# A change to a kernel

A Trainium2 kernel in Tile for eight cores. Each change is traced through the code before it is run; then its result is given, and at the end why.

## The kernel

This version passes the check below. Parts that the changes do not touch are left out, as marked.

~~~python
import numpy as np
import concourse.bass as bass
from concourse import mybir
from concourse.dve_ops import TENSOR_ADD_SAT
F = mybir.dt.float32
R = mybir.dt.float32r
B = mybir.dt.bfloat16
H = mybir.dt.float16
AF = mybir.ActivationFunctionType
OP = mybir.AluOpType
AX = mybir.AxisListType
PSUM = bass.MemoryType.PSUM
NEG = -30000.0
def input_shard_spec():
    ax = ("core_a", "core_b", "hbm")
    return {"x": (ax, None, None), "cond_2048": (ax, None)}
# ... lines 17 to 23 stand in the diff
    bdm = ((p // 16)[:, None] == np.arange(8)[None]).astype(np.float32)
    q = p % 32
    c0 = np.where(np.arange(32)[None] > q[:, None], NEG, 0.0)
# ... lines 27 to 33 stand in the diff
        o += a.shape[1]
    return np.concatenate([a for _, a in parts], 1).astype(np.float32), off
def kernel(tc, ins, outs):
    nc = tc.nc
    V, S, G, T, D = nc.vector, nc.scalar, nc.gpsimd, nc.tensor, nc.sync
# ... lines 39 to 41 left out
    x = ins["x"]
    tab_np, toff = _tables()
    tab_d = nc.inline_tensor(tab_np, name="tabs")
    import contextlib
    es = contextlib.ExitStack()
# ... lines 47 to 54 stand in the diff
            i = ring[0] % ring[1]
# ... lines 56 to 63 stand in the diff
            def advance(self):
                cur[0], self.end = self, self.ready
                self.done = next(self.gen, "end") == "end"
                self.ready = self.end
                cur[0] = None
        cur, clk = [None], {"T": 0.0, "S": 0.0, "G": 0.0, "V": 0.0}
        def spend(e, us):
            g = cur[0]
            clk[e] = max(clk[e], g.ready if g else 0.0) + us
            if g:
                g.end = max(g.end, clk[e] + 0.12)
        class Engine:
            def __init__(self, e, eng, fixed, each):
                self.__dict__.update(e=e, eng=eng, fixed=fixed, each=each)
            def __getattr__(self, name):
                fn = getattr(self.eng, name)
                def call(*a, **k):
                    o = a[1] if name == "tensor_reduce" else k["out"] if "out" in k else a[0]
                    n = int(np.prod(o.shape[1:]))
# ... lines 83 to 88 stand in the diff
                        us += 0.35
                    spend(self.e, us)
                    return fn(*a, **k)
                return call
        dma_S, dma_G = S, G
        T, S = Engine("T", nc.tensor, 0, 0), Engine("S", nc.scalar, 0.14, 0.0007)
        V, G = Engine("V", nc.vector, 0.07, 0.00105), Engine("G", nc.gpsimd, 0.15, 0.0019)
        def par(*gens):
            gens = list(gens)
            while gens:
                for g in list(gens):
                    if next(g, "end") == "end":
                        gens.remove(g)
                yield
        def chain(*gens):
            for g in gens:
                yield from g
        es.enter_context(nc.allow_non_contiguous_dma("small parameter columns"))
# ... lines 107 to 109 left out
        tab = cst.tile([128, tab_np.shape[1]], F, name="tab")
        D.dma_start(out=tab[:], in_=tab_d[:])
        winT = cst.tile([128, 2, 1024], B, name="winT", tag="winT")
        for i in range(2):
            D.dma_start(out=winT[:, i, :], in_=c_("W_in")[:, i * 128:(i + 1) * 128], transpose=True)
        xbt = cst.tile([128, 4, 256], B, name="xbt", tag="xbt")
        dma_S.dma_start(out=xbt[:], in_=x.rearrange("b t d -> (b t) d").rearrange("(n p) d -> p n d", p=128))
        wc_b = cst.tile([128, 4, 4], B, name="wc_b")
        dma_S.dma_start(out=wc_b[:], in_=c_("W_conv").rearrange("(n p) o k -> p n (o k)", p=128))
        temb = cst.tile([8, 512], B, name="temb")
        dma_S.dma_start(out=temb[:], in_=ins["cond_2048"][:, :])
        bcr = cst.tile([1, 512], B, name="bcr")
        dma_S.dma_start(out=bcr[:], in_=c_("b_conv").rearrange("(o n) -> o n", o=1))
        lnrow = cst.tile([128, 2, 512], B, name="lnrow")
        D.dma_start(out=lnrow[:, 0, :], in_=c_("ln_g")[:].partition_broadcast(128))
        D.dma_start(out=lnrow[:, 1, :], in_=c_("ln_b")[:].partition_broadcast(128))
        wxT_b = cst.tile([128, 4, 48], B, name="wxT_b")
        dmaT(wxT_b, c_("W_xproj"), 4)
        wxdt = cst.tile([16, 512], B, name="wxdt", tag="wxdt")
        dma_G.dma_start(out=wxdt[:], in_=c_("W_xproj")[32:48, :])
        wdtT = cst.tile([16, 16], B, name="wdtT")
        dma_G.dma_start(out=wdtT[:], in_=c_("W_dt").rearrange("a b -> b a"))
        prow = cst.tile([128, 4, 16], B, name="prow")
        for i, ap in enumerate((c_("b_dt"), c_("A_log"), f_("qn_w"), f_("kn_w"))):
            (dma_G if i < 2 else D).dma_start(out=prow[:, i, :], in_=ap[:].partition_broadcast(128))
        pcol = cst.tile([128, 8], B, name="pcol")
        for o, n, ap in ((0, 4, c_("D")), (4, 2, f_("n1_w")), (6, 2, f_("n2_w"))):
            D.dma_start(out=pcol[:, o:o + n], in_=ap.rearrange("(n p) -> p n", p=128))
        WT, wbf = {}, {}
        warm = cst.tile([128, 512], B, name="warm")
        ss0 = cst.tile([128, 8], B, name="ss0")
        identB = cst.tile([128, 128], B, name="identB")
        tb = lambda n: tab[:, toff[n][0]:toff[n][0] + toff[n][1]]
# ... lines 143 to 164 stand in the diff
        repf = cst.tile([128, 4], F, name="repf")
        nA = cst.tile([128, 1], F, name="nA")
        identH = cst.tile([128, 128], H, name="identH")
        negH = cst.tile([128, 128], H, name="negH")
        wqs = cst.tile([128, 1], F, name="wqs")
        diagD = cst.tile([128, 4, 128], R, name="diagD")
        pcf = cst.tile([128, 8], F, name="pcf")
        n1, n2 = pcf[:, 4:6], pcf[:, 6:8]
        WT["W_out"] = cst.tile([128, 4, 256], R, name="R_W_out")
        WT["wqk"] = cst.tile([128, 2, 512], R, name="R_wqk")
        WT["wo"] = cst.tile([128, 2, 256], R, name="R_wo")
        WT["gate"] = cst.tile([128, 2, 4], R, name="R_gate")
# ... lines 177 to 180 left out
        oute = cst.tile([128, 2, 2, 256], B, name="oute")
        Mt, cps, ys = {}, {}, {}
        VPs = [None, None]
        def loads2():
            def loadT(ap, rows, cols, name, tag=None):
                t = cst.tile([128, cols // 128, rows], B, name="T_" + name, tag=tag or "T_" + name)
                dmaT(t, ap, cols // 128)
                return t
            wbf["W_out"] = loadT(c_("W_out"), 256, 512, "W_out_b", tag="xbt")
            wqkb = wbf["wqk"] = cst.tile([128, 2, 512], B, name="wqkb")
            for s_, n in enumerate(("wq", "wk")):
# ... lines 192 to 195 left out
            gTb = wbf["gate"] = cst.tile([128, 2, 4], B, name="gTb")
            for i in range(2):
                D.dma_start(out=gTb[:, i, :], in_=f_("gate_w")[:, i * 128:(i + 1) * 128].rearrange("e p -> p e"))
            xres = wbf["xres"] = cst.tile([128, 4, 256], B, name="xres")
# ... lines 200 to 202 left out
            for n, r, cc in (("e2_l1", 512, 256), ("e3_down", 256, 256), ("e2_l2", 512, 512), ("e3_up", 512, 256),
                             ("e2_l3", 512, 512), ("e0_up", 512, 256), ("e3_out", 256, 512),
                             ("e1_w1", 512, 256), ("e1_w2", 512, 256), ("e0_down", 256, 512), ("e2_l4", 256, 512),
                             ("e1_down", 256, 512)):
                WT[n] = loadT(f_(n), r, cc, n)
# ... lines 208 to 214 stand in the diff
            G.memset(eps[:, 0:1], 1e-5)
# ... lines 216 to 225 stand in the diff
                T.matmul(w[:], warm[:, 0:128], warm[:], start=True, stop=True)
        def diag_conv():
            V.tensor_copy(wc[:], wc_b[:])
            for j in range(4):
                for k in range(4):
                    if j % 2:
                        G.tensor_scalar(diagW[:, j, k, :], identF, wc[:, j, k:k + 1], 0.0, op0=OP.mult, op1=OP.add)
# ... lines 233 to 239 stand in the diff
            for d in range(2):
                ps = W4(B)
                for n in range(4):
                    T.transpose(ps[:, n * 128:(n + 1) * 128], xbt[:, n, d * 128:(d + 1) * 128], identB[:])
# ... lines 244 to 259 stand in the diff
            V.tensor_tensor(repm[:, 0:2], prow[:, 0:2], tb("dmask").unsqueeze(1).to_broadcast([128, 2, 16]), op=OP.mult)
            V.tensor_reduce(repf[:, 0:2], repm[:, 0:2], axis=AX.X, op=OP.add)
            S.activation(nA[:], repf[:, 1:2], AF.Tanh)
            V.tensor_scalar(nA[:], nA[:], -0.01, None, op0=OP.mult)
            V.tensor_copy(wxT[:, :, 0:32], wxT_b[:, :, 0:32])
            ps = W4()
            for j in range(4):
                T.matmul(ps[:, j * 16:(j + 1) * 16], wxdt[:, j * 128:(j + 1) * 128], wdtT[:], start=True, stop=True)
            V.tensor_copy(wxT[:, :, 32:48], ps[:, 0:64].rearrange("p (j k) -> p j k", j=4))
# ... lines 269 to 275 stand in the diff
        def prep(c):
            first = c == 0
            ps = W4()
# ... lines 279 to 286 stand in the diff
            xc = wk.tile([128, 512], F, name="xc", tag="p2k", bufs=3)
            mv = wk.tile([128, 2], F, name="mv", bufs=2)
            rs = wk.tile([128, 2], F, name="rs", bufs=2)
            if first:
# ... lines 291 to 312 left out
            if first:
                V.scalar_tensor_tensor(z[:], xc[:], mv[:, 0:1], lnrow[:, 0, :], op0=OP.subtract, op1=OP.mult)
                V.scalar_tensor_tensor(xn[:, c, :], z[:], rs[:, 0:1], lnrow[:, 1, :], op0=OP.mult, op1=OP.add)
            else:
# ... lines 317 to 319 left out
                S.activation(z[:], xc[:], AF.Identity, scale=rs[:, 0:1], bias=mr[:])
                yield
                G.tensor_tensor(z[:], z[:], lnrow[:, 0, :], op=OP.mult)
                G.tensor_tensor(xn[:, c, :], z[:], lnrow[:, 1, :], op=OP.add)
# ... lines 324 to 327 left out
            xnf = xn[:, c, :].bitcast(F)
# ... lines 329 to 335 left out
            for j in range(4):
                T.transpose(ps[:, j * 128:(j + 1) * 128], xnf[:, j * 128:(j + 1) * 128], identF)
            yield
            (V.tensor_copy if first else S.copy)(xnT[:].rearrange("p j t -> p (j t)"), ps[:])
# ... lines 340 to 348 left out
            E = wk.tile([128, 3, 8, 16], R, name="E")
            (V if first else G).tensor_tensor(E[:], dbl[:].rearrange("p (q d) -> p q d", q=3).unsqueeze(2).to_broadcast([128, 3, 8, 16]),
                                              tb("bmask").unsqueeze(1).unsqueeze(3).to_broadcast([128, 3, 8, 16]), op=OP.mult)
# ... lines 352 to 354 left out
            for q in range(3):
                T.matmul(ps[:, q * 16:(q + 1) * 16], E[:, q].rearrange("p b d -> p (b d)"), selF[:], start=True, stop=True)
            yield
            th = wk.tile([128, 16], F, name="th", bufs=2)
# ... lines 359 to 365 stand in the diff
            if c < 2:
                src, E2 = ps, V
                yield
                V.tensor_scalar(ad[:], th[:], nA[:], 1.0, op0=OP.mult, op1=OP.add)
            else:
                src, E2 = bc, G
                S.copy(bc[:, 0:32], ps[:, 0:32])
                S.activation(ad[:], th[:], AF.Identity, scale=nA[:], bias=one[:])
# ... lines 374 to 376 left out
                                 op0=OP.mult, op1=OP.add)
            if c > 1:
                yield
            V.reciprocal(rP[:], P_all[:, sl])
# ... lines 381 to 388 stand in the diff
            E2.tensor_scalar(nL_all[:, sl], rP[:], -10.0, 0.0, op0=OP.mult, op1=OP.add)
            yield
# ... lines 391 to 450 stand in the diff
            yg = wk.tile([128, 512], F, name="yg", tag="s2k", bufs=SB)
            if c < 3:
                yc = wk.tile([128, 512], F, name="yc", tag="s2k", bufs=SB)
                S.copy(yc[:], ys[c][:])
                yield
                G.tensor_tensor(yg[:], yc[:], sg[:, c, :], op=OP.mult)
                yield
            else:
                V.tensor_tensor(yg[:], ys[c][:], sg[:, c, :], op=OP.mult)
            yield
            ps = W4()
# ... lines 462 to 471 stand in the diff
                G.tensor_scalar(diagD[:, j, :], identF, pcf[:, j:j + 1], 0.0, op0=OP.mult, op1=OP.add)
            yield
            G.tensor_copy(hm[:].rearrange("p g i q -> p (g i) q"), tb("bdm").unsqueeze(2).to_broadcast([128, 8, 32]))
            yield
            G.tensor_copy(cm[0][:].rearrange("p (g k) -> p g k", k=32), tb("c0").unsqueeze(1).to_broadcast([128, 16, 32]))
            yield
            G.tensor_copy(cm[1][:].rearrange("p (g k) -> p g k", k=64), tb("c1").unsqueeze(1).to_broadcast([128, 8, 64]))
            yield
        def late_consts2():
            S.copy(identH[:], identF)
            S.mul(negH[:], identF, -1.0)
            yield
            G.tensor_tensor(repm[:, 2:4], prow[:, 2:4], tb("dmask").unsqueeze(1).to_broadcast([128, 2, 16]), op=OP.mult)
            yield
            V.tensor_reduce(repf[:, 2:4], repm[:, 2:4], axis=AX.X, op=OP.add)
            V.tensor_tensor(wqs[:], repf[:, 2:3], repf[:, 3:4], op=OP.mult)
            V.tensor_scalar(wqs[:], wqs[:], 0.25, None, op0=OP.mult)
            yield
            S.copy(WT["W_out"][:].rearrange("p a b -> p (a b)"), wbf["W_out"][:].rearrange("p a b -> p (a b)"))
            yield
            S.copy(WT["wqk"][:].rearrange("p a b -> p (a b)"), wbf["wqk"][:].rearrange("p a b -> p (a b)"))
            yield
            S.copy(WT["wo"][:].rearrange("p a b -> p (a b)"), wbf["wo"][:].rearrange("p a b -> p (a b)"))
            G.tensor_copy(WT["gate"][:], wbf["gate"][:])
            yield
# ... lines 497 to 513 left out
        def post(h, tail):
            K = 32 * (h + 1)
            NG = 512 // K
            yT = yT2[h]
            tsl = slice(h * 32, h * 32 + 32)
            flip = [0]
            def cp(dst, src, scale=None, eng=None):
                if eng is None:
                    flip[0] ^= 1
                    eng = "V" if tail and flip[0] else "S"
                if eng == "V":
                    if scale is None:
                        V.tensor_copy(dst, src)
                    else:
                        V.tensor_scalar(dst, src, scale, None, op0=OP.mult)
                elif scale is None:
                    S.copy(dst, src)
                else:
                    S.activation(dst, src, AF.Copy, scale=scale)
# ... lines 533 to 552 left out
            for bg in range(2):
                if tail and bg:
                    V.tensor_scalar(hh[:, bg, :], x1[:, bg, :], ss[:, bg, 2:3], None, op0=OP.mult)
                else:
                    S.activation(hh[:, bg, :], x1[:, bg, :], AF.Copy, scale=ss[:, bg, 2:3])
            after_exp(S.activation(dummy[:, 0:1], hh[:, 0, 0:1], AF.Sqrt, scale=0.0, bias=one[:]))
            yield
            ps = W4()
            for d in range(2):
                for bg in range(2):
                    T.transpose(ps[:, (d * 2 + bg) * 128:(d * 2 + bg + 1) * 128], hh[:, bg, d * 128:(d + 1) * 128], identF)
            yield
            yield
            hT = wk.tile([128, 2, 256], R, name="hT", tag="rT", bufs=2)
            for d in range(2):
                cp(hT[:, d, :], ps[:, d * 256:(d + 1) * 256], scale=n1[:, d:d + 1])
            yield
            def qkpath():
                qkp = []
                ssq = wk.tile([128, 2, 32], F, name="ssq", bufs=2)
                for bg in range(2):
# ... lines 574 to 576 left out
                    qkp.append(ps)
                    yield
                sqs = []
                for bg in range(2):
                    sq2 = wk.tile([128, 512], F, name="sq2", tag="s2k", bufs=SB)
                    S.activation(sq2[:], qkp[bg][:], AF.Square)
                    sqs.append(sq2)
# ... lines 584 to 587 left out
                S.activation(ssq[:], ssq[:], AF.Sqrt, scale=1.0 / 16, bias=eps[:, 1:2])
                S.activation(dummy[:, 1:2], ssq[:, 0, 0:1], AF.Exp, scale=0.0)
# ... lines 590 to 595 left out
                else:
                    qks = []
                    for bg in range(2):
                        q_ = wk.tile([128, 512], F, name="qks", tag="s2k", bufs=SB)
                        S.copy(q_[:], qkp[bg][:])
                        qks.append(q_)
                    yield
                for bg in range(2):
                    (V if tail else G).tensor_tensor(qn[:, bg, :].rearrange("p (h d) -> p h d", d=16),
                                    qks[bg][:].rearrange("p (h d) -> p h d", d=16),
                                    ssq[:, bg, :].unsqueeze(2).to_broadcast([128, 32, 16]), op=OP.mult)
# ... lines 607 to 616 left out
                cp(qT[:].rearrange("p f t -> p (f t)"), ps[:, 0:512], scale=wqs[:], eng="S")
# ... lines 618 to 621 left out
                for hg in range(4):
                    qv = qT[:, hg // 2, :].rearrange("p (b q) -> p b q", q=32)
                    if not tail and hg % 2:
                        for i in range(4):
                            S.activation(qe[:, hg, :, i, :], qv, AF.Copy, scale=tb("bdm")[:, (hg % 2) * 4 + i:(hg % 2) * 4 + i + 1])
                    else:
                        (V if tail else G).tensor_tensor(
                            qe[:, hg], qv.unsqueeze(2).to_broadcast([128, 8, 4, 32]),
                            hm[:, hg % 2].unsqueeze(1).to_broadcast([128, 8, 4, 32]), op=OP.mult)
                    yield
            VP0, VP1 = VPs
            def vpath():
# ... lines 634 to 638 left out
                psv = [W4() for _ in range(h + 1)]
                for b in range(8):
                    for g in range(nrep):
                        for d in range(2):
                            if h == 0:
                                T.matmul(psv[0][g * 32:(g + 1) * 32, b * 64:(b + 1) * 64], hH[:, d, b, 0:32], WT["wv"][:, d, g * 64:(g + 1) * 64],
                                         start=(b == 0 and d == 0), stop=(b == 7 and d == 1), tile_position=(0, g * 32), skip_group_check=True)
                            else:
                                T.matmul(psv[b // 4][g * 64:(g + 1) * 64, (b % 4) * 128:(b % 4 + 1) * 128], hH[:, d, b, 0:64],
                                         WT["wv"][:, d, :].rearrange("k (p g f) -> k p g f", p=2, g=2)[:, :, g, :],
                                         start=(b % 4 == 0 and d == 0), stop=(b % 4 == 3 and d == 1), tile_position=(0, g * 64), skip_group_check=True)
# ... lines 650 to 660 left out
            qe = cst.tile([128, 4, 8, 4, 32], H, name="qe", tag="win")
            yield from par(qkpath(), vpath())
            nb = NG // 4
            AT = cst.tile([128, 16 * (h + 1) // 2, 128], H, name="AT" + str(h), tag="winT")
            def scores(b0):
                sp = W4()
                T.matmul(sp[:], identH[:], cm[h][:], start=True, stop=False, skip_group_check=True)
                for bl in range(nb):
                    for hg in range(4):
                        gi = bl * 4 + hg
                        T.matmul(sp[:, gi * K:(gi + 1) * K], qe[:, hg, b0 + bl].rearrange("p i q -> p (i q)"),
                                 kT[:, hg // 2, b0 + bl, 0:K], start=False, stop=False, skip_group_check=True)
# ... lines 673 to 677 left out
                T.matmul(sp[:], negH[:], mx[:, 0:NG].unsqueeze(2).to_broadcast([128, NG, K]), start=False, stop=True, skip_group_check=True)
                yield
                A = wk.tile([128, 512], H, name="A", bufs=2)
                last_exp[0] = S.activation(A[:], sp[:], AF.Exp)
                if b0 == 3 * nb:
                    last_exp[0] = S.activation(dummy[:, 2:3], A[:, 0:1], AF.Gelu, scale=0.0)
# ... lines 684 to 691 left out
            yield from par(scores(0), chain(skip(SK), scores(nb)))
            if h:
                yield from par(scores(2 * nb), chain(skip(SK), scores(3 * nb)))
            hoT = wk.tile([128, 2, 256], R, name="hoT", tag="rT", bufs=2)
            pst = W4()
            def pvs(bg):
                ao = W4()
                for bl in range(4):
                    b = bg * 4 + bl
                    prt = slice(bl * 32, bl * 32 + 32)
                    for i in range(4):
                        if h == 0:
                            T.matmul(ao[prt, 0:272].rearrange("p (g i d) -> p g i d", g=4, i=4)[:, :, i, :], AT[:, b, i * 32:(i + 1) * 32],
                                     VP0[:, b, i], start=True, stop=True, tile_position=(0, bl * 32), skip_group_check=True)
                        else:
                            for p in range(2):
                                T.matmul(ao[prt, 0:272].rearrange("p (q g i d) -> p q g i d", q=2, g=2, i=4)[:, p, :, i, :],
                                         AT[:, b * 2 + p, i * 32:(i + 1) * 32], VP1[:, b, p, i], start=True, stop=True,
                                         tile_position=(0, bl * 32), skip_group_check=True)
# ... lines 711 to 716 left out
                V.tensor_tensor(an[:].rearrange("p (h d) -> p h d", d=16), av[:, :, 0:16], rc[:].unsqueeze(2).to_broadcast([128, 16, 16]), op=OP.mult)
                yield
                for ft in range(2):
                    T.transpose(pst[:, (ft * 2 + bg) * 128:(ft * 2 + bg + 1) * 128], an[:, ft * 128:(ft + 1) * 128], identF)
# ... lines 721 to 746 left out
            for bg in range(2):
                if tail and bg:
                    V.tensor_scalar(xf[:, bg, :], x1[:, bg, :], s2[:, bg, 2:3], None, op0=OP.mult)
                else:
                    S.activation(xf[:, bg, :], x1[:, bg, :], AF.Copy, scale=s2[:, bg, 2:3])
            yield
            ps = W4()
            for d in range(2):
                for bg in range(2):
                    T.transpose(ps[:, (d * 2 + bg) * 128:(d * 2 + bg + 1) * 128], xf[:, bg, d * 128:(d + 1) * 128], identF)
            yield
            yield
            xfB = wk.tile([128, 2, 256], B, name="xfB", bufs=2)
            xfR = wk.tile([128, 2, 256], R, name="xfR", tag="rT", bufs=2)
            for d in range(2):
                cp(xfB[:, d, :], ps[:, d * 256:(d + 1) * 256], scale=n2[:, d:d + 1], eng="V" if tail else "S")
                cp(xfR[:, d, :], ps[:, d * 256:(d + 1) * 256], scale=n2[:, d:d + 1], eng="S")
            yield
            lp = W4()
            for bg in range(2):
                for d in range(2):
                    T.matmul(lp[:, bg * 4:bg * 4 + 4], xfR[:, d, bg * 128:(bg + 1) * 128], WT["gate"][:, d, :], start=(d == 0), stop=(d == 1))
# ... lines 769 to 775 left out
            V.tensor_tensor(le[:], lg[:], lm[:].unsqueeze(2).to_broadcast([128, 2, 4]), op=OP.subtract)
            yield
            ld = wk.tile([128, 2, 4], F, name="ld", bufs=2)
            S.activation(le[:], le[:], AF.Tanh, scale=0.5)
            cmp = wk.tile([128, 2, 4, 4], F, name="cmp", bufs=2)
            ceq = wk.tile([128, 2, 4, 4], F, name="ceq", bufs=2)
            lj = lg[:].unsqueeze(2).to_broadcast([128, 2, 4, 4])
            li = lg[:].unsqueeze(3).to_broadcast([128, 2, 4, 4])
            V.tensor_tensor(cmp[:], lj, li, op=OP.is_gt)
            V.tensor_tensor(ceq[:], lj, li, op=OP.is_equal)
            V.tensor_tensor(ceq[:], ceq[:], tb("tri").rearrange("p (i j) -> p i j", j=4).unsqueeze(1).to_broadcast([128, 2, 4, 4]), op=OP.mult)
# ... lines 787 to 800 left out
            yield
            zs = wk.tile([128, 2], F, name="zs", bufs=2)
            V.scalar_tensor_tensor(zs[:], zz[:, :, 0], 1e-8, zz[:, :, 1], op0=OP.mult, op1=OP.add)
            V.reciprocal(zs[:], zs[:])
# ... lines 805 to 815 stand in the diff
                        for k in range(nk):
                            T.matmul(ps[:, mm * 256:(mm + 1) * 256], WT[w][:, k, (m0 + mm) * 128:(m0 + mm + 1) * 128], src[:, k, :],
                                     start=(k == 0), stop=(k == nk - 1))
                        yield
# ... lines 820 to 822 left out
            def down(w, src, e, last=False):
                ps = W4()
                for bg in range(2):
                    for k in range(4):
                        T.matmul(ps[:, bg * 256:bg * 256 + 192], src[:, k, bg * 128:(bg + 1) * 128], WT[w][:, k, 64:256], start=(k == 0), stop=(k == 3))
                    yield
                for bg in range(2):
                    dst = oute[:, h, bg, 64:256] if last else acc[:, bg, 64:256]
                    V.scalar_tensor_tensor(dst, ps[:, bg * 256:bg * 256 + 192], wt[:, bg, e:e + 1], acc[:, bg, 64:256], op0=OP.mult, op1=OP.add)
                    yield
            a = yield from up("e2_l1", xfB, 2, 4, "h2a")
            a3 = yield from up("e3_down", xfB, 2, 2, "h3a")
            a = yield from up("e2_l2", a, 4, 4, "h2b")
            a3 = yield from up("e3_up", a3, 2, 4, "h3b")
# ... lines 837 to 843 stand in the diff
                    for mm in range(2):
                        for k in range(2):
                            T.matmul(ps[:, mm * 256:(mm + 1) * 256], WT[w][:, k, (m0 + mm) * 128:(m0 + mm + 1) * 128], xfB[:, k, :], start=(k == 0), stop=(k == 1))
                    yield
                tn = wk.tile([128, 512], F, name="tn", tag="s2k", bufs=SB)
                S.activation(tn[:], p1[:], AF.Tanh, scale=0.5)
                yield
                V.scalar_tensor_tensor(tn[:], tn[:], 1.0, p1[:], op0=OP.add, op1=OP.mult)
                yield
                V.scalar_tensor_tensor(h1[:, m0:m0 + 2, :].rearrange("p m t -> p (m t)"), tn[:], 0.5, p2[:], op0=OP.mult, op1=OP.mult)
# ... lines 854 to 856 left out
            yield from down("e1_down", h1, 1, last=True)
        def run(*gens):
            gens = list(gens)
            while gens:
                for g in list(gens):
                    if next(g, "end") == "end":
                        gens.remove(g)
        def skip(n):
            for _ in range(n):
# ... lines 866 to 872 stand in the diff
                                  mybir.DependencyInfo(mybir.DependencyClass.NoSync, mybir.DependencyReason.DATA))
        ET = mybir.EngineType
        with tc.manual_schedule(engines={ET.PE, ET.Activation, ET.DVE, ET.Pool}):
            consts()
            keep_warm(9)
            transpose_x()
# ... lines 879 to 892 stand in the diff
            for _ in range(4):
# ... lines 894 to 900 stand in the diff
            next(p0)
            next(p0)
            next(p0)
            next(p1)
            next(p1)
            next(p0)
            next(p0)
            next(p1)
            next(p0)
            keep_warm(4)
# ... lines 911 to 940 stand in the diff
                    again = False
                    for g in list(bg):
                        pr = g in preps.values()
                        if g.ready > now + 0.1 or clk["T"] > now + 0.25 or not pr and max(clk["S"], clk["G"]) > now + 1.5:
                            continue
                        g.advance()
                        again = True
                        if g.done:
                            bg.remove(g)
                if t in preps:
                    while not preps[t].done:
# ... lines 952 to 960 stand in the diff
        post1 = post(1, True)
        at0, at1 = None, None
        while at0 != "moe" or at1 != "exp":
            if at0 != "moe":
                at0 = next(post0)
            if at1 != "exp":
# ... lines 967 to 973 stand in the diff
                                               remote_sem=recv, repeat="R p f -> S p R f")
                cc.wait_inc(recv, 16, acquire=[every[:]])
            ov = out.rearrange("(r g b) (h t) d -> h g b t r d", g=2, b=4, t=32)
            for i in range(8):
                eng = (D, dma_S, dma_G, D, dma_S, D, dma_S, dma_G)[i] if h else (D, dma_G)[i % 2]
                eng.dma_start(out=ov[h, i // 4, i % 4], in_=every[(i % 4) * 32:(i % 4 + 1) * 32, :, i // 4, :])
~~~

## The check

Each version is built for the chip and then run in the instruction-level simulator with its race detector on. The run must end, and the outputs must be finite and agree with the reference within bounds. A version can fail by a data race, a semaphore race, a deadlock, NaN or inf, wrong values, a read of memory that it has not written, or a refusal by the build. The simulator fills memory that was never written with NaN and refuses most reads of bytes that still belong to an earlier tile. Tile gives a tile its slot at its first write; tiles of one tag take their slots in the order in which the code first writes them, while other ready work may be reordered; a deadlock over slots is found when the kernel is built.

## Change 1, to the kernel above

~~~diff
--- before.py
+++ after.py
@@ -17,7 +17,7 @@
 def _tables():
     p = np.arange(128)
     ident = np.eye(128)
-    tt, bb = p // 8, p % 8
+    tt, bb = p % 32 // 8 * 4 + p // 32, p % 8
     sel = (tt[:, None] == np.arange(16)[None]).astype(np.float32)
     bmask = (bb[:, None] == np.arange(8)[None]).astype(np.float32)
     mtb = (sel[:, :, None] * bmask[:, None, :]).reshape(128, 128)
@@ -27,7 +27,7 @@
     c1 = np.where(np.arange(64)[None] > (32 + q)[:, None], NEG, 0.0)
     tri = np.tril(np.ones((4, 4)), -1).reshape(1, 16).repeat(128, 0)
     parts = [("ident", ident), ("sel", sel), ("bmask", bmask), ("mtb", mtb), ("bdm", bdm),
-             ("c0", c0), ("c1", c1), ("tri", tri), ("dmask", (p % 16)[:, None] == np.arange(16)[None])]
+             ("c0", c0), ("c1", c1), ("tri", tri), ("selq", (p % 32 // 8)[:, None] == np.arange(4)[None]), ("dmask", (p % 16)[:, None] == np.arange(16)[None])]
     off, o = {}, 0
     for n, a in parts:
         off[n] = (o, a.shape[1])
@@ -47,8 +47,8 @@
     with es:
         cst = es.enter_context(tc.tile_pool(name="cst", bufs=1))
         wk = es.enter_context(tc.tile_pool(name="wk", bufs=1))
-        psU = es.enter_context(tc.tile_pool(name="psU", bufs=2, space=PSUM))
-        psY = es.enter_context(tc.tile_pool(name="psY", bufs=2, space=PSUM))
+        psU = es.enter_context(tc.tile_pool(name="psU", bufs=3, space=PSUM))
+        psY = es.enter_context(tc.tile_pool(name="psY", bufs=1, space=PSUM))
         psW = es.enter_context(tc.tile_pool(name="psW", bufs=4, space=PSUM))
         ring = [0, 4]
         def W4(dt=F, n=512):
@@ -56,8 +56,8 @@
             ring[0] += 1
             if i < 4:
                 return psW.tile([128, n], dt, name="w4", tag="w4")
-            p = (psU, psY)[i % 2]
-            return p.tile([128, n], dt, name="w8", tag=("u", "y")[i % 2])
+            p = psY if i == 7 else psU
+            return p.tile([128, n], dt, name="w8", tag="y" if i == 7 else "u")
         class Part:
             def __init__(self, gen):
                 self.gen, self.ready, self.end, self.done = gen, 0.0, 0.0, False
@@ -83,6 +83,8 @@
                     us = self.fixed + self.each * n
                     if name == "matmul":
                         us = max(int(np.prod(k.get("rhs", a[2] if len(a) > 2 else None).shape[1:])), 128 if a[1].dtype == R else 64) / 1950.0
+                        if "tile_position" in k:
+                            us *= o.shape[0] * a[1].shape[0] / 16384
                     elif name == "transpose":
                         us = 0.13
                     elif self.e == "G" and k.get("op") == OP.pow:
@@ -143,22 +145,23 @@
         identF = tb("ident")
         wc = cst.tile([128, 4, 4], F, name="wc")
         diagW = cst.tile([128, 4, 4, 128], R, name="diagW", tag="tW")
-        ind = cst.tile([8, 512], B, name="ind")
+        ind = cst.tile([8, 32 + 512], B, name="ind")
         ones1 = cst.tile([1, 128], B, name="ones1")
         expo = cst.tile([128, 4], F, name="expo")
         eps = cst.tile([128, 2], F, name="eps")
         zero16 = cst.tile([128, 16], F, name="zero16")
         one = cst.tile([128, 1], F, name="one")
-        xT = cst.tile([128, 2, 512], B, name="xT")
-        xr = cst.tile([128, 4, 24 + 512], R, name="xr", tag="tR")
+        xT = cst.tile([128, 2, 32 + 512], B, name="xT")
+        xTg = cst.tile([128, 2, 4, 128], B, name="xTg")
+        xr = cst.tile([128, 4, 4, 224], R, name="xr", tag="tR")
         sg = cst.tile([128, 4, 512], H, name="sg")
-        xn = cst.tile([128, 4, 512], R, name="xn")
+        xn = cst.tile([128, 4, 512], R, name="xn", tag="xn")
         P_all = cst.tile([128, 64], F, name="P_all")
         L_all = cst.tile([128, 64], F, name="L_all")
         nL_all = cst.tile([128, 64], F, name="nL_all")
         xnTs = [cst.tile([128, 4, 128], R, name=f"xnT{i}") for i in range(2)]
-        CPE = cst.tile([128, 18, 128], R, name="CPE", tag="CPE")
-        gs = [cst.tile([128, 512], R, name=f"gs{i}") for i in range(4)]
+        CPE = cst.tile([128, 16, 32], R, name="CPE")
+        gs = [cst.tile([128, 512], R, name=f"gs{i}", tag=f"gs{i}") for i in range(8)]
         wxT = cst.tile([128, 4, 48], R, name="wxT")
         selF = cst.tile([128, 16], R, name="selF")
         repm = cst.tile([128, 4, 16], F, name="repm")
@@ -208,7 +211,8 @@
         def consts():
             V.memset(warm[:], 0.0)
             S.activation(ss0[:], warm[:, 0:8], AF.Silu)
-            G.memset(xr[:, :, 0:24].bitcast(F), 0.0)
+            G.memset(xT[:, :, 0:32], 0.0)
+            G.memset(ind[:, 0:32], 0.0)
             G.memset(ones1[:], 1.0)
             G.memset(expo[:, 0:2], -0.5)
             G.memset(expo[:, 2:4], 0.5)
@@ -216,10 +220,9 @@
             G.memset(eps[:, 1:2], 1.1920929e-07)
             G.memset(zero16[:], 0.0)
             G.memset(one[:], 1.0)
-            V.memset(gs[3][:].bitcast(F), 0.0)
-            G.tensor_copy(ind[:].rearrange("p (t b) -> p t b", b=8), tb("ident")[0:8, 0:8].unsqueeze(1).to_broadcast([8, 64, 8]))
-            for q in range(4):
-                G.memset(CPE[:, q * 4:(q + 1) * 4, :].bitcast(F), 0.0)
+            V.memset(gs[7][:].bitcast(F), 0.0)
+            G.tensor_copy(ind[:, 32:].rearrange("p (t b) -> p t b", b=8), tb("ident")[0:8, 0:8].unsqueeze(1).to_broadcast([8, 64, 8]))
+            G.memset(CPE[:].bitcast(F), 0.0)
         def keep_warm(n):
             w = W4()
             for i in range(n):
@@ -233,7 +236,7 @@
                     else:
                         V.tensor_scalar(diagW[:, j, k, :], identF, wc[:, j, k:k + 1], None, op0=OP.mult)
         def hold_warm(t):
-            T.matmul(ys[(t - 1) // 16][:], warm[:, 0:128], warm[:], start=False, stop=False, skip_group_check=True)
+            T.matmul(yopen[0][:], warm[:, 0:128], warm[:], start=False, stop=False, skip_group_check=True)
         xps = []
         def transpose_x():
             V.tensor_copy(identB[:], identF)
@@ -244,16 +247,21 @@
                 xps.append(ps)
         def permute(lo, hi):
             for d in range(2):
-                (V.tensor_copy if d else S.copy)(xT[:, d, lo * 8:hi * 8].rearrange("p (t b) -> p t b", b=8),
+                (V.tensor_copy if d else S.copy)(xT[:, d, 32 + lo * 8:32 + hi * 8].rearrange("p (t b) -> p t b", b=8),
                                                        xps[d][:].rearrange("p (b t) -> p t b", b=8)[:, lo:hi])
-        def inproj(a, n):
+        def inproj(c, first):
+            def cols(src, d=None):
+                at = src if d is None else src[:, d]
+                w = lambda o: at[:, o:o + 128].rearrange("p (u v b) -> p v u b", v=4, b=8)
+                return w(c * 128)[:, 1:4], w(c * 128 + 32)
             for j in range(4):
                 ps = W4()
-                for d in range(2):
-                    T.matmul(ps[:, 0:n], winT[:, d, j * 128:(j + 1) * 128], xT[:, d, a:a + n], start=(d == 0), stop=False)
-                T.matmul(ps[:, 0:n], temb[:, j * 128:(j + 1) * 128], ind[:, a:a + n], start=False, stop=True)
-                (S.copy if j % 2 or a else V.tensor_copy)(xr[:, j, 24 + a:24 + a + n], ps[:, 0:n])
-                if a:
+                for i, (lh, xs) in enumerate([(winT[:, d, j * 128:(j + 1) * 128], cols(xT, d)) for d in range(2)] +
+                                             [(temb[:, j * 128:(j + 1) * 128], cols(ind))]):
+                    T.matmul(ps[:, 0:96], lh, xs[0], start=(i == 0), stop=(i == 2), skip_group_check=True)
+                    T.matmul(ps[:, 96:224], lh, xs[1], start=False, stop=(i == 2), skip_group_check=True)
+                (S.copy if j % 2 or not first else V.tensor_copy)(xr[:, j, c, :], ps[:, 0:224])
+                if not first:
                     yield
         def smallw():
             V.tensor_copy(selF[:], tb("sel"))
@@ -269,7 +277,7 @@
         def gate(c):
             ps = W4()
             for d in range(2):
-                T.matmul(ps[:], xT[:, d, c * 128:(c + 1) * 128], winT[:, d, 512:1024], start=(d == 0), stop=(d == 1))
+                T.matmul(ps[:], xTg[:, d, c, :], winT[:, d, 512:1024], start=(d == 0), stop=(d == 1))
             yield
             S.activation(sg[:, c, :], ps[:], AF.Silu)
             yield
@@ -279,8 +287,7 @@
             T.matmul(ps[:], ones1[:], bcr[:], start=True, stop=False, skip_group_check=True)
             for j in range(4):
                 for k in range(4):
-                    o = c * 128 + 24 - 8 * (3 - k)
-                    T.matmul(ps[:, j * 128:(j + 1) * 128], xr[:, j, o:o + 128], diagW[:, j, k, :], start=False,
+                    T.matmul(ps[:, j * 128:(j + 1) * 128], xr[:, j, c, 32 * k:32 * k + 128], diagW[:, j, k, :], start=False,
                              stop=(j == 3 and k == 3), skip_group_check=True)
                 if not first:
                     yield
@@ -359,7 +366,7 @@
             ad = wk.tile([128, 16], F, name="ad", bufs=2)
             rP = wk.tile([128, 16], F, name="rP", bufs=2)
             bc = wk.tile([128, 48], F, name="bc", bufs=2)
-            Vt = wk.tile([128, 16, 8], F, name="Vt")
+            Vt = wk.tile([128, 4, 4, 8], F, name="Vt")
             cp = wk.tile([128, 16], F, name="cp", bufs=2)
             sl = slice(c * 16, c * 16 + 16)
             S.activation(th[:], ps[:, 32:48], AF.Tanh, bias=repf[:, 0:1])
@@ -381,8 +388,8 @@
             if c > 1:
                 yield
             E2.tensor_tensor(bc[:, 32:48], src[:, 0:16], rP[:], op=OP.mult)
-            E2.tensor_tensor(Vt[:], bc[:, 32:48].unsqueeze(2).to_broadcast([128, 16, 8]),
-                             tb("bdm").unsqueeze(1).to_broadcast([128, 16, 8]), op=OP.mult)
+            E2.tensor_tensor(Vt[:], bc[:, 32:48].rearrange("p (u v) -> p v u", v=4).unsqueeze(3).to_broadcast([128, 4, 4, 8]),
+                             tb("bdm").unsqueeze(1).unsqueeze(1).to_broadcast([128, 4, 4, 8]), op=OP.mult)
             cps[c] = cp
             E2.tensor_tensor(cp[:], src[:, 16:32], P_all[:, sl], op=OP.mult)
             E2.tensor_scalar(L_all[:, sl], rP[:], 10.0, 0.0, op0=OP.mult, op1=OP.add)
@@ -391,60 +398,63 @@
             if c > 1:
                 yield
             ps = W4()
-            T.transpose(ps[:, 0:128], Vt[:].rearrange("p t b -> p (t b)"), identF)
+            T.transpose(ps[:, 0:128], Vt[:].rearrange("p v u b -> p (v u b)"), identF)
             yield
             Vx = wk.tile([128, 128], F, name="Vx")
-            S.copy(Vx[:], ps[:, 0:128])
-            for qf in range(4):
-                if qf % 2 == 0:
-                    m = wk.tile([128, 8, 128], R, name="Mt", bufs=4)
-                    Mt[c, qf // 2] = m
-                o = slice((qf % 2) * 4, (qf % 2) * 4 + 4)
-                if first and qf < 2 or not first and qf == 1 or qf == 3:
-                    (V if first and qf < 2 else G).tensor_tensor(
-                        m[:, o], Vx[:].unsqueeze(1).to_broadcast([128, 4, 128]),
-                        tb("sel")[:, qf * 4:qf * 4 + 4].unsqueeze(2).to_broadcast([128, 4, 128]), op=OP.mult)
-                else:
-                    for k in range(4):
-                        S.activation(m[:, o.start + k], Vx[:], AF.Copy, scale=tb("sel")[:, qf * 4 + k:qf * 4 + k + 1])
-                yield
+            (V.tensor_copy if first else S.copy)(Vx[:], ps[:, 0:128])
+            m = Mt[c] = wk.tile([128, 4, 128], R, name="Mq", bufs=2)
+            for q in range(2) if first else range(1):
+                o = (slice(0, 1), slice(1, 4))[q] if first else slice(0, 4)
+                n = o.stop - o.start
+                (V if first and q == 0 else G).tensor_tensor(
+                    m[:, o], Vx[:].unsqueeze(1).to_broadcast([128, n, 128]),
+                    tb("selq")[:, o].unsqueeze(2).to_broadcast([128, n, 128]), op=OP.mult)
+            yield
         def cpe_write(t):
             if t > 63 or t % 4:
                 return
             c, tl = t // 16, t % 16
-            G.tensor_tensor(diag4(tl), cps[c][:, tl:tl + 4].unsqueeze(2).to_broadcast([128, 4, 8]),
+            q = tl // 4
+            G.tensor_tensor(CPE[:, tl:tl + 4, q * 8:q * 8 + 8], cps[c][:, tl:tl + 4].unsqueeze(2).to_broadcast([128, 4, 8]),
                             tb("bdm").unsqueeze(1).to_broadcast([128, 4, 8]), op=OP.mult)
-        def diag4(tl):
-            return CPE[:].rearrange("p t f -> p (t f)")[:, tl * 136:(tl + 4) * 136].rearrange("p (k s) -> p k s", s=136)[:, :, 0:8]
         us = {}
         def u_mm(t):
             if t > 63:
                 return
             c, tl = t // 16, t % 16
             us[t] = psU.tile([128, 512], F, name="u", tag="u")
-            T.matmul(us[t][:], Mt[c, tl // 8][:, tl % 8, :], xn[:, c, :], start=True, stop=True)
-        def y_mm(t):
-            c, tl = t // 16, t % 16
-            if tl == 0:
+            g = slice(tl % 4 * 32, tl % 4 * 32 + 32)
+            T.matmul(us[t][:], Mt[c][g, tl // 4, :], xn[g, c, :], start=True, stop=True, tile_position=(tl % 4 * 32, 0))
+        yopen = [None]
+        def y_mm(t0):
+            c = t0 // 16
+            if t0 % 16 == 0:
                 y = ys[c] = psY.tile([128, 512], F, name="y", tag="y")
                 for j in range(4):
                     T.matmul(y[:, j * 128:(j + 1) * 128], xnTs[c % 2][:, j, :], diagD[:, j, :], start=(j == 0), stop=False,
                              skip_group_check=True)
-            T.matmul(ys[c][:], CPE[:, tl, :], gs[t % 4][:], start=False, stop=(tl == 15), skip_group_check=True)
+            for t in range(t0, t0 + 4):
+                o = t % 4 * 32
+                T.matmul(ys[c][o:o + 32, :], CPE[:, t % 16, :], gs[t % 8][:], start=False, stop=(t % 16 > 11),
+                         tile_position=(0, o), skip_group_check=True)
+            yopen[0] = None if t0 % 16 == 12 else ys[c]
         ends = {-1: 0.0, -2: 0.0}
         u_ends = {}
         def step(t):
-            clk["T"] = max(clk["T"], ends[t - 1] + 0.1)
-            u_mm(t + 1)
-            u_ends[t + 1] = clk["T"]
-            prev = gs[(t - 1) % 4][:].bitcast(F)
+            if t % 2:
+                clk["T"] = max(clk["T"], ends[t - 1] + 0.1)
+                u_mm(t + 1)
+                u_mm(t + 2)
+                u_ends[t + 1] = u_ends[t + 2] = clk["T"]
+            prev = gs[(t - 1) % 8][:].bitcast(F)
             clk["V"] = max(clk["V"], ends[t - 1] + 0.2, u_ends.get(t, 0.0) + 0.1)
-            nc.vector.custom_op(TENSOR_ADD_SAT, out=gs[t % 4][:], in0=us[t][:], in1=prev, s0=L_all[:, t:t + 1], s1=nL_all[:, t:t + 1])
+            nc.vector.custom_op(TENSOR_ADD_SAT, out=gs[t % 8][:], in0=us[t][:], in1=prev, s0=L_all[:, t:t + 1], s1=nL_all[:, t:t + 1])
             clk["V"] += 0.723
             ends[t] = clk["V"]
-            if t > 0:
-                y_mm(t - 1)
-            cpe_write(t + CL)
+            if t % 4 == 0:
+                if t:
+                    y_mm(t - 4)
+                cpe_write(t)
         CL = 3
         def yout(c):
             h, cl = c // 2, c % 2
@@ -462,10 +472,16 @@
             for j in range(4):
                 T.transpose(ps[:, j * 128:(j + 1) * 128], yg[:, j * 128:(j + 1) * 128], identF)
             yield
-            S.copy(yT2[h][:, :, :, cl * 16:(cl + 1) * 16].rearrange("p j b t -> p j t b"),
-                   ps[:].rearrange("p (j t b) -> p j t b", j=4, b=8))
+            for v in range(4):
+                S.copy(yT2[h][:, :, :, cl * 16 + v:(cl + 1) * 16:4].rearrange("p j b u -> p j u b"),
+                       ps[:].rearrange("p (j v u b) -> p j v u b", j=4, v=4, b=8)[:, :, v])
             yield
         SB = 5
+        def gate_cols():
+            for d in range(2):
+                G.tensor_copy(xTg[:, d].rearrange("p c (v u b) -> p c v u b", v=4, b=8),
+                              xT[:, d, 32:].rearrange("p (c u v b) -> p c v u b", c=4, u=4, v=4))
+                yield
         def late_consts():
             G.tensor_copy(pcf[:], pcol[:])
             for j in range(4):
@@ -805,11 +821,11 @@
             V.tensor_tensor(wt[:], wt[:], zs[:].unsqueeze(2).to_broadcast([128, 2, 4]), op=OP.mult)
             G.tensor_copy(oute[:, h, :, 0:64], acc[:, :, 0:64])
             yield "moe"
+            def hidden(nm, name):
+                hid[0] += 1
+                return cst.tile([128, nm, 256], B, name=name + str(h), tag=f"gs{hid[0] % 8}")
             def up(w, src, nk, nm, name, func=AF.Gelu):
-                if name in ("h3a", "h3b"):
-                    o = wk.tile([128, nm, 256], B, name=name, tag="hid", bufs=3)
-                else:
-                    o = wk.tile([128, nm, 256], B, name=name, tag="Mt", bufs=4)
+                o = hidden(nm, name)
                 for m0 in range(0, nm, 2):
                     ps = W4()
                     for mm in range(2):
@@ -837,7 +853,7 @@
             a = yield from up("e2_l3", a, 4, 4, "h2c")
             a0 = yield from up("e0_up", xfB, 2, 4, "h0")
             yield from down("e3_out", a3, 3)
-            h1 = wk.tile([128, 4, 256], B, name="h1", tag="hid", bufs=3)
+            h1 = hidden(4, "h1")
             for m0 in range(0, 4, 2):
                 p1, p2 = W4(), W4()
                 for w, ps in (("e1_w1", p1), ("e1_w2", p2)):
@@ -866,7 +882,7 @@
                 yield
         yT2 = [cst.tile([128, 4, 8, 32], R, name="yTa"), None]
         SK = 2
-        last_exp = [None]
+        last_exp, hid = [None], [0]
         def after_exp(one):
             if last_exp[0] is not None:
                 tc.add_manual_dep(one.ins, last_exp[0].ins.name,
@@ -879,14 +895,14 @@
             keep_warm(2)
             permute(0, 16)
             diag_conv()
-            run(inproj(0, 128))
+            run(inproj(0, True))
             keep_warm(2)
             permute(16, 64)
             smallw()
             loads2()
             run(vpinit(0))
             run(vpinit(1))
-            p0, p1, rest, lc = prep(0), prep(1), inproj(128, 384), late_consts()
+            p0, p1, rest, lc = prep(0), prep(1), inproj(1, False), chain(inproj(2, False), gate_cols(), late_consts(), inproj(3, False))
             next(p0)
             run(rest)
             keep_warm(3)
@@ -894,7 +910,6 @@
                 next(p0)
             keep_warm(3)
             next(p0)
-            next(lc)
             next(p0)
             next(p1)
             next(p1)
@@ -911,30 +926,31 @@
             next(p0)
             keep_warm(5)
             run(p0)
-            for t in range(CL):
-                cpe_write(t)
             u_mm(0)
+            u_mm(1)
             for e in clk:
                 clk[e] = 0.0
             p1 = Part(p1)
             bg = [p1, Part(chain(lc, gate(0), gate(1), late_consts2(), gate(2), gate(3)))]
-            post0, preps = None, {12: p1}
+            post0, preps = None, {13: p1}
             for t in range(64):
                 step(t)
                 if t == 2:
-                    preps[27] = Part(prep(2))
-                    bg.insert(0, preps[27])
+                    preps[29] = Part(prep(2))
+                    bg.insert(0, preps[29])
                 if t == 16:
-                    preps[43] = Part(prep(3))
-                    bg.insert(0, preps[43])
-                if t == 18:
-                    bg.append(Part(yout(0)))
-                if t == 33:
+                    preps[45] = Part(prep(3))
+                    bg.insert(0, preps[45])
+                if t in (16, 48):
+                    g = Part(yout(t // 16 - 1))
+                    g.advance()
+                    bg.append(g)
+                if t == 32:
                     post0 = Part(chain(yout(1), post(0, False)))
+                    post0.advance()
                     bg.insert(0, post0)
                 if t == 49:
                     yT2[1] = cst.tile([128, 4, 8, 32], R, name="yTb", tag="tR")
-                    bg.append(Part(yout(2)))
                 now = ends[t]
                 again = True
                 while again:
@@ -952,9 +968,9 @@
                         preps[t].advance()
                     if preps[t] in bg:
                         bg.remove(preps[t])
-                while t > 0 and t % 16 and clk["T"] + 0.263 < now:
+                while yopen[0] is not None and clk["T"] + 0.263 < now:
                     hold_warm(t)
-            y_mm(63)
+            y_mm(60)
             run(*[g.gen for g in bg if g is not post0], yout(3))
             post0 = post0.gen
         ring[1] = 8
@@ -967,7 +983,7 @@
                 at1 = next(post1)
         run(post0, post1)
         for h in range(2):
-            every = cst.tile([128, 8, 2, 256], B, name=f"every{h}", tag=("CPE", "win")[h])
+            every = cst.tile([128, 8, 2, 256], B, name=f"every{h}", tag=("xn", "win")[h])
             with tc.collective(replica_groups=[list(range(8))], shared_outs=[every[:]], sems=1) as cc:
                 (recv,) = cc.sems
                 cc.remote_dma_broadcast_einops(every[:].rearrange("p r a d -> p r (a d)"), oute[:, h].rearrange("p g d -> p (g d)"),
~~~

### Trace

1. Hunks in order.
- `_tables`: `tt` becomes `p % 32 // 8 * 4 + p // 32`; a 4-column table `selq` is added.
- Pools: `psU` 3 bufs, `psY` 1, `psW` 4; `W4` sends ring index 7 to tag `y`, 4 to 6 to `u`.
- Cost model: tiled matmuls are scaled.
- Tiles: `ind`, `xT` gain 32 leading columns; `xTg` is new; `xr` is `[128, 4, 4, 224]`; `xn` gets a tag; `CPE` is `[128, 16, 32]`; `gs` has 8 tagged tiles.
- `consts`: memsets on the new pads, `gs[7]`, all of `CPE`.
- `permute`, `inproj`, `gate`, `prep`: new column order; `hold_warm` now writes `yopen[0]`.
- `Vt`, `Mt`, `cpe_write`, `u_mm`, `y_mm`, `step`: row and column tiling, u two steps ahead, y four steps at once.
- `yout`, `gate_cols`, `up`/`hidden`, the main loop, `every0` on tag `xn`.

2. Token order. Partition p = v*32 + u*8 + b holds time tt = u*4 + v. `bmask` uses p%8 = b, which agrees. `sel[p, t]` marks tt = t; `selF` is used to collapse E in `prep`, whose free side is (b d), giving per-(b,d) values at each t. That agrees. `mtb` is in the table list, but no printed line uses it.

3. Convolution. `cols` takes `at[:, o:o+128]` as (u v b) and orders v u b. `w(c*128)[:, 1:4]`: `xT` has a 32-column pad, so storage column s is token-time s/8 - 4. `w(c*128)` covers times 16c-4 to 16c+11, with v = 1..3 and u = 0..3: times 16c-4+4u+v. `w(c*128+32)` covers times 16c to 16c+15. The layout is seven blocks of 32 columns: block i (0..2) has time 16c+4u+(i-3), and block 3+v has 16c+4u+v. Tap k reads `32*k : 32*k+128`, blocks k to k+3: block k+v has time 16c+4u+v+k-3. The old form read an offset of -8*(3-k), the same shift. Correct. The maximum index for c=3 is 384+32+128 = 544, the tile's width. Pads are zero in `xT` and in `ind`, so times below 0 give zero.

4. Do the matmul operands stay legal? `cols(xT, d)` gives `[128, 3, 4, 8]` moving, 96 columns; dims are partition plus v, u, b, where v step 8, u step 32, b step 1: three free dims. The output `ps[:, 0:96]` is flat, with an equal element count. Whether the builder wants equal shapes: the passing code already gives flat outputs from shaped operands, for example `negH` with `[128, NG, K]` into `sp[:]`, and `ao` shaped outputs, so counts decide. `ind` is `[8, 544]` with `temb[:, ...]` on 8 partitions. Both bf16. Fine.

5. Accumulate bits. i=0: the first matmul on 0:96 has start=True, clearing the bank's bits in all quadrants. The second on 96:224 has start=False; its bits are clear, so it overwrites. The next pairs accumulate. The PSUM page of the Trainium skill allows exactly this, `first_mm` only on the first matmul of the bank with disjoint columns. The next copy reads 0:224, all written.

6. Early timing of `permute`. `inproj(0, True)` after `permute(0, 16)`: storage columns 0..160 are read. `permute(0,16)` writes 32..160, and the pad covers 0..32. Chunk 1 reads columns 128..288, after `permute(16,64)`. `ind[:, 32:]` is filled by `G.tensor_copy` with `[8, 64, 8]` out of 512 columns. Correct. `inproj(c, True)` yields nothing, but the function contains `yield`, so `run` works.

7. `first` for `inproj(0, True)`: `(S.copy if j % 2 or not first else V.tensor_copy)`. `xr` is float32r written by engines, as before. `xr[:, j, c, :]` slices are contiguous. A `prep(2)` needs `inproj(2)`, issued in `lc`, and `prep(3)` needs `inproj(3)`, last in `chain(inproj(2), gate_cols(), late_consts(), inproj(3))`. Are they issued before their readers? `lc` is no longer advanced before the loop (the `next(lc)` was removed), and it is consumed in the background. `preps[29] = Part(prep(2))` is inserted at the front at t=2, and its first advance traces the `xr[:, j, 2, ...]` reads. If `inproj(2)` has not been traced by then, the read is of unwritten memory. Is it a certain order?

8. At t=0 `bg` is [p1, lc-Part]. The inner loop repeats while any g advanced, with the condition `g.ready > now + 0.1 or clk["T"] > now + 0.25 or not pr and max(S, G) > now + 1.5`. `inproj(2)` yields four times, one per j; each advance costs 6 matmuls on T and one copy on S. Per j, 96 columns and 128 columns at bf16: max(96,64)/1950 = 0.049 and 0.066, three each: 0.345 us. The copy is 0.14 + 0.0007*224 = 0.297, so g.end is about clk + 0.12.

9. Clock at t=0: V starts at max(0, ends[-1]+0.2, 0.1) = 0.2, then ends[0] = 0.923. now = 0.923. Part p1 advances from ready 0 while allowed. The lc Part's first advance: T about 0.35, S about 0.65, ready about 0.77 ≤ 1.02. The second: T to about 1.11 (max(0.35, 0.77)+0.345), S 1.41, ready 1.53 > 1.02, so stopped. clk T 1.11 ≤ 1.17. At t=1: now = 0.923+0.2+0.723 = 1.85; ready 1.53 passes; T 1.88, S 2.18, ready 2.3 > 1.95. Stops. At t=2: now about 2.77. Third done; fourth j=3 advances only if T and ready permit: ready 2.3 ≤ 2.87.

10. But at t=2, `preps[29]` is inserted at index 0 before the inner loop, after `step(2)`. So `prep(2)` may advance first with `ready` = 0. Its first segment, before the first yield in the printed lines: `ps = W4()`, the bias matmul, then for j=0 four taps, `if not first: yield`. The j loop yields after each j, so the first advance reads only `xr[:, 0, 2, :]`. Writes of j=0 were traced at t=0. The second reads j=1, the third j=2, the fourth j=3. Does `prep(2)` pass lc's j? At t=2, lc has finished three advances (j=0,1,2) on this estimate, and a race for j=3 remains.

11. The inner `while again` loop visits prep(2), p1, lc in turn, one advance each. prep(2) j=0, then lc j=3 in the same pass if allowed. prep(2) needs three passes to reach j=3, each with `g.ready` rising. Its bias matmul and four float32r taps cost 512/1950 = 0.26 plus 4*0.066 = 0.27 for j=0; ready becomes T+0.12. So clk T moves past now+0.25 soon, and lc could be blocked by T while prep(2) is blocked equally: the T test is common to both. lc additionally is blocked by S/G: S is at most about now+1.5 only if the p1 work loads it. G carries `consts` items before the clock reset to 0; `cpe_write` uses G directly through the wrapper.

12. Correction check on step 9: p1 competes from the start. p1 also uses T, S, G and V. p1 was inserted earlier and its advances take T: transposes of 0.13 each, and `late` parts. prep(1) is `first=False`; G ops such as `z` mult cost 0.15+512*0.0019 = 1.12 each, two of them 2.25 us, and E of 384 elements 0.88 us. So `max(S, G) > now + 1.5` can block lc after p1's G segments. With G at 2.25+ at t=0 against now+1.5 = 2.42 it may or may not block. p1 has already had at least nine `next` calls in the preamble, five or more printed, so its conv (four yields) and part of the norm lie behind it. The remaining G work after t=0 is E, Mq and a bit of norm. Mq for c=1 costs 0.15+512*0.0019 = 1.12, since `first` is False. Also prep(1) for c<2 uses E2 = V.

13. Also prep(2) priority: it is a prep and not blocked by S/G. So a state exists where lc is blocked for G while prep(2) runs j=0..3 of chunk 2. With lc at j=0..2 after t=2 or fewer, would prep(2) reach unwritten `xr[:, j, 2]`? prep(2)'s j=0 advance at t=2 costs T 0.53, then ready = T+0.12, so roughly two j per step are possible. lc needs G ≤ now+1.5. By t=2, now is about 2.8, the threshold 4.3; total p1 G work by then is E 0.88 plus Mq 1.12 with `cpe_write(0)` 0.15+32*0.0019 = 0.21, below 4.3. S: p1's copies of 512 at 0.5 each plus lc's. It stays near now. So lc is not blocked by that estimate, and j=3 is traced at t=2 or shortly after. prep(2) cannot reach its fourth advance in the same round before lc's one. Question closed as likely fine, though it depends on the model's numbers.

14. `prep(3)` starts at t=16 and needs `inproj(3)`, the tail of `lc`. lc's middle: gate_cols two G copies of 512 (1.12 each), `late_consts` G pieces: `pcf`, four diagD of 128 (0.39 each) in one advance, hm 0.64, cm 1.12, cm 1.12. The sum is about 7 us, plus prep(2)'s G load (z 2.25, E 0.88, E2 work, Mq 1.12, the small norm ops and the two pow ops 1.9; about 7.3). By t=16 now is about 15.7 us and the threshold 17.2. By these counts about 14 us of G work plus cpe fits, so inproj(3) begins about t=14 or so. The dependence is tight, but prep(3) itself takes four yields for j.

15. `diagD` before `y_mm(0)`: now first called in `step(4)` with t0=0, reading `diagD` and `xnTs[0]`. diagD is written in the first segment of `late_consts`, after inproj(2) (4 advances) and gate_cols (2 yields, but the advance after the second yield enters late_consts). Previously `next(lc)` ran before the loop, ensuring diagD before `y_mm(0)` at t=1. Now lc must make 7 advances by the end of the t=3 round. Advances: j0, j1 at t=0; j2 at t=1; j3 at t=2 (or j2/j3), then gate_cols d=0 and d=1, then diagD.

16. Count with care. A segment ends at its yield: advance 1..4 are j=0..3 each ending at the yield after its copy. Advance 5 is gate_cols d=0, 6 is d=1, 7 is `pcf` copy plus diagD. Before `step(4)`, rounds at t=0,1,2,3 are available. Readiness: after advance 3 ready about 2.3 (t=1); t=2 with now 2.77, limit 2.87: advance 4 at ready 2.3: T max(clk T, 2.3)+0.345 = 2.65 or more, S 2.95, ready 3.07 > 2.87, stop. t=3 with now 3.69, limit 3.79: advance 5: G max(clk G, 3.07)+1.12 = 4.19, ready 4.31 > 3.79, stop. So advances 6 and 7 fall at t=4 and later, after `step(4)` has traced `y_mm(0)`.

17. Can lc be faster? Each advance starts no earlier than its `ready`, since `spend` uses `max(clk[e], g.ready)`. A lower bound on the chain: four inproj segments at 0.345+0.297+0.12 = 0.76 each give 3.05; the copies' cost is spent on S after T without waiting, since clk S = max(clk S, g.ready)+0.297 uses g.ready, not T's end. So S ends at ready+0.297, T at ready+0.345; end = ready + 0.465. Step 9's 0.77 is corrected to 0.465 per segment: four give 1.86. Then gate_cols 1.12+0.12 = 1.24 twice: 4.35. Advance 7 needs ready 4.35 ≤ now+0.1.

18. When is now at t=3? ends[0] = 0.2+0.723 = 0.923; ends[1] = 1.846, given u_ends early; step(1) sets T = ends[0]+0.1 = 1.02 plus two u matmuls at 0.26*0.25 = 0.066 each, 1.15; u_ends+0.1 = 1.25 for t=2. ends[2] = 2.77, ends[3] = 3.69. Limit at t=3: 3.79 < 4.35. These are the lower bounds for lc, unless V is delayed by other work: V's clock also advances with p1's V ops, `clk["V"] = max(clk["V"], ...)`. p1 with E2 = V and c<2 spends V time: Vt 128 elements 0.20, several small ops near 0.09 each, bn statistics perhaps. Total V work of p1 in four steps may be 1 to 2 us, which delays ends[3] by the part exceeding the 0.2 gap per step. A delay of 0.56 us is needed by t=3.

19. So p1's V work: `ad` 0.087, `rP` 0.087, bc 0.087, Vt 0.204, cp 0.087, L_all and nL_all 0.087 each, P-related unseen ones, all in one segment, since the yields among them are under `if c > 1`. A total near 0.8 us or more in one segment; against a slack of 0.2 per step it delays less than that. V ops add on top of ends[t]: V = ends[t]+ops, while the next start is max(V, ends[t]+0.2). Three rounds (t=0..2) absorb 0.6. So a delay of 0.56 needs about 1.16 us clustered, or 0.76 in one round. p1's ready-chain likely reaches this segment too late for that. Also lc shares T with p1 and can be delayed itself. T's test can delay lc as well: `clk["T"] > now + 0.25`.

20. Finding: `y_mm(0)` in `step(4)` reads `diagD[:, j, :]` before the background trace has emitted the diagD writes. Tile records dependencies in trace order, so the matmul reads a tile nobody has written. `diagD` is a `cst` tile with no other writer printed; lines 177 to 180 are left out, though they are declarations by position. In the removed code `next(lc)` closed this.

21. Remaining places. `CPE` blocks: cpe_write(t) at t%4==0 after y_mm(t-4), columns q*8 within [32]; the layout partition (v,u,b) matches with u = q. Off-diagonals stay zero. `gs` ring 8 suffices: y_mm(t0) reads gs of t0..t0+3, next overwritten at t0+8. Row tiles: u_mm uses partitions 32v on `Mt` and `xn` and writes a full 128-row `us[t]` tile of its own bank. The two adjacent u tiles are separate psU slots. With 3 slots, u(t), u(t+1), u(t+2) live together: allowed. y_mm's column tiles write different quadrants of one bank; start=(j==0) precedes. Stop at t%16>11 suits each quadrant. `psY` at one slot: ys[c+1] first written at step(16c+20), yout(c) first reads ys[c] by `g.advance()` at t=16 or 48, after y_mm(12) in step(16). `post0.advance()` at t=32 likewise. yc copies to SBUF. `ring[1]=8` later: index 7 uses the sole y slot, ys[3] released by its yout. `hidden` reuses `gs` tags at 2 KiB: 4*256*2 = 2048 bytes, same size.

22. Weighing. The convolution order, the accumulate bits and the tiling agree by hand. The order of the `lc` generator against `y_mm(0)` depends on the cost clock: lc's bound of 4.35 us exceeds the limit of 3.79 at t=3, with V delays able to narrow it by an unseen amount. The forecast is that the first fault met is a read of `diagD` before it is written, which the simulator would show as a never-written read; if the clock is delayed enough by p1, the version would pass instead.

Verdict before the run: it reads memory that it has not written, or goes out of bounds (chance of passing: 42 in 100).

### Result

The version read memory that it had not written, or went out of bounds.

~~~text
concourse.bass_interp.WorkerFailure: Worker process crashed during simulation: 1 (exit code 1), 2 (exit code 1), 3 (exit code 1), 4 (exit code 1), 5 (exit code 1), 6 (exit code 1), 7 (exit code 1), 8 (exit code 1)
Worker 1 raised RuntimeError: Attempt to read data for sbuf tensor diagD_181 (id: 56) accessed memory that's uninitialized
(The other workers' errors are in this exception's `raised`, and on stderr.)
~~~

## Trying a fix

Step 20 found this fault: `diagD_181` is `diagD`, read by `y_mm(0)` in `step(4)` before the seventh advance of `lc` writes it, the deleted `next(lc)` having done so. Worker 1's message is printed; all eight crashed. The writes need a fixed place before the loop; `inproj(3)` and `gate(0)` risk the same slip.

~~~diff
--- before.py
+++ after.py
@@ -903,5 +903,5 @@
             run(vpinit(0))
             run(vpinit(1))
-            p0, p1, rest, lc = prep(0), prep(1), inproj(1, False), chain(inproj(2, False), gate_cols(), late_consts(), inproj(3, False))
+            p0, p1, rest, lc = prep(0), prep(1), inproj(1, False), late_consts()
             next(p0)
             run(rest)
@@ -911,4 +911,5 @@
             keep_warm(3)
             next(p0)
+            next(lc)
             next(p0)
             next(p1)
@@ -932,5 +933,5 @@
                 clk[e] = 0.0
             p1 = Part(p1)
-            bg = [p1, Part(chain(lc, gate(0), gate(1), late_consts2(), gate(2), gate(3)))]
+            bg = [p1, Part(chain(inproj(2, False), gate_cols(), inproj(3, False), gate(0), lc, gate(1), late_consts2(), gate(2), gate(3)))]
             post0, preps = None, {13: p1}
             for t in range(64):
~~~

One `next(lc)` now runs the `pcf` copy and all four `diagD` writes before the loop, whatever the cost clock says. `inproj(3)` and `gate(0)` move ahead of the mask constants, whose readers come only in `post`. The order of `inproj(2)` against `prep(2)` still rests on the clock. Later faults that the crash hid, in the `gs` tags of `hidden`, the single `psY` slot or the tiled matmuls, are the main risk. Chance of passing: 60 in 100.

The patched version was refused by the build.

~~~text
(Matmult: I-637)Source Kernel "test_kernel:timed_kernel"File "kernel.py",line 93 [INTERNAL_ERROR] [NCC_IXCG864] ISA check failed - Please open a support ticket at https:/issues/new. You may also be able to obtain more information using the 'XLA_IR_DEBUG' and 'XLA_HLO_DEBUG' environment variables.
~~~

### A second try, on top of the first

The message names neither `diagD` nor uninitialized memory: it is a refusal by the build, so it does not show whether the first fault is gone. `I-637` is a `Matmult`, and line 93 of kernel.py is likely the shared `Engine` wrapper, so neither names the call. The change adds `tile_position` to float32r operands in `u_mm` (32 rows) and `y_mm` (32 columns); printed tiled calls that already passed have H stationary operands. The PSUM page of the Trainium skill says that float32r matmuls force `col_grp` to 0xf. That contradicts the 32-column groups of `y_mm` at offsets 32, 64 and 96, so it is the likely refusal. The repair must keep the tiles and drop float32r there: reading the same bytes as F does. `u_mm` gets this too, as its row tiles share the untested mix.

~~~diff
--- before.py
+++ after.py
@@ -425,5 +425,5 @@
             us[t] = psU.tile([128, 512], F, name="u", tag="u")
             g = slice(tl % 4 * 32, tl % 4 * 32 + 32)
-            T.matmul(us[t][:], Mt[c][g, tl // 4, :], xn[g, c, :], start=True, stop=True, tile_position=(tl % 4 * 32, 0))
+            T.matmul(us[t][:], Mt[c][g, tl // 4, :].bitcast(F), xn[g, c, :].bitcast(F), start=True, stop=True, tile_position=(tl % 4 * 32, 0))
         yopen = [None]
         def y_mm(t0):
@@ -436,5 +436,5 @@
             for t in range(t0, t0 + 4):
                 o = t % 4 * 32
-                T.matmul(ys[c][o:o + 32, :], CPE[:, t % 16, :], gs[t % 8][:], start=False, stop=(t % 16 > 11),
+                T.matmul(ys[c][o:o + 32, :], CPE[:, t % 16, :].bitcast(F), gs[t % 8][:].bitcast(F), start=False, stop=(t % 16 > 11),
                          tile_position=(0, o), skip_group_check=True)
             yopen[0] = None if t0 % 16 == 12 else ys[c]
~~~

Both operands of each tiled scan matmul become F, so float32r's full column group is no longer asked for. Bytes, tiles and accumulate flags stay, and the clock model gives the same cost because 512 columns exceed either floor. The risks are that plain fp32 tiles are refused too, that `I-637` is another call such as `inproj` with its three free dimensions, or that a later fault still hides. Chance of passing: 60 in 100.

The patched version passed the check.

The pass confirms that the fixed `next(lc)` and plain F in both tiled scan matmuls together suffice; the patched version was not run on a chip. Both faults are cured, at the price of float32r there. No run tested `u_mm` or `y_mm` alone, so `u_mm` may need no change, nor was the move of `inproj(3)` and `gate(0)` tested alone. That `hH` is H is a guess at left-out lines. `inproj(2)` before `prep(2)` still rests on the clock.

## Why change 1 failed

Tile takes dependencies from the order of tracing, so a matmul traced before its operand's writer has no earlier write to wait for; this follows from the first message and the code's order. Before the change, the unconditional `next(lc)` put that writer ahead of the whole scan. On a chip (not run) the first y chunk would add products with whatever SBUF held.

The second fault is one of instruction form. The Trainium skill's page "PSUM — Partial Sum Buffer" says that a float32r matmul forces the full column group, which does not fit `y_mm`'s output tiles at offsets 32, 64 and 96. Before the change `u_mm` and `y_mm` used the whole array, so the full group was the right one. The refusal names no call and the runs changed both, so that `y_mm` is the refused one is the likely reading, not a proven one. That plain fp32 operands are accepted in these tiles, the pass shows.

The trace in hindsight. The forecast was right, and the decisive step is 16, whose bound for the seventh advance steps 17 and 18 recount to 4.35 against 3.79.

Step 12 is false: "p1 has already had at least nine `next` calls in the preamble, five or more printed". The preamble has five `next(p1)` in all, and four of them end in the convolution. The fifth stops no later than the `yield` after `S.activation(z[:], ...)`. So the two G operations of 1.12 each, a multiply and an add, were still ahead at t=0, and the G work that steps 12 and 13 count for p1 leaves them out.

The ready times 2.3, 3.07 and 4.31 and the advance counts in steps 10 and 16 rest on step 9's 0.77, which step 17 corrects to 0.465. By that bound the sixth advance can come at t=3 (ready about 3.1 against 3.79), so step 16's "advances 6 and 7 fall at t=4 and later" holds by it only for the seventh, the one that matters. Step 19's load of p1 rested partly on left-out lines; the result settles that it did not save the order.

Step 13's doubt about `xr` for chunk 2 did not come true in the patched version, which keeps that order on the clock and passed. Steps 21 and 22 checked the tiles for partitions, banks and slots but not for the operands' dtype, and so missed the second fault.

To carry over. When a change removes an unconditional advance of a generator or puts other work ahead of its writes, count the advances left before the first fixed-place reader of the tile it writes. When it gives a matmul a tile position, check that the operands' dtype allows that tile.
